# A change to a kernel

A Trainium2 kernel in raw Bass. Each change is traced through the code before it is run; then its result is given, and at the end why.

## The inputs

From the reference program:

~~~python
kernel_name = 'mk_vit_tower_cls_d1_tok_img768_r4_82b0e2'
~~~

The reference program's inputs, by name, type and shape:

~~~text
x: float32 [16, 3, 96, 96]
cls_tok: float32 [1, 1, 192]
L0_tok_ln_gamma: float32 [3840]
L0_tok_ln_beta: float32 [3840]
L0_tok_W: float32 [3840, 192]
L0_tok_b: float32 [192]
L0_attn_qkv_w: float32 [576, 192]
L0_attn_qkv_b: float32 [576]
L0_attn_proj_w: float32 [192, 192]
L0_attn_proj_b: float32 [192]
L0_ffn_in_weight: float32 [768, 192]
L0_ffn_in_bias: float32 [768]
L0_ffn_out_weight: float32 [768, 192]
~~~

## The kernel

This version passes the check below. Parts that the changes do not touch are left out, as marked.

~~~python
from contextlib import ExitStack
import concourse.bass as bass
from concourse import mybir
F32 = mybir.dt.float32
ALU = mybir.AluOpType
ACT = mybir.ActivationFunctionType
AX = mybir.AxisListType
NIMG, CH, IMG, PS = 16, 3, 96, 16
GR = IMG // PS
ROWS = NIMG * GR
N = GR * GR + 1
T = NIMG * N
HID, HALF = 192, 96
NH, D = 12, 16
NSH = 5
FEAT = PS * PS * CH * NSH
NCHUNK = 2 * CH + 2
FFN = 768
NF = FFN // 128
NT = -(-T // 128)
TILES = [(128 * i, min(128, T - 128 * i)) for i in range(NT)]
NPAIR = NIMG // 2
PP = 64 + N
G3 = 3 * N
VW = D + 1
TH = T // 2
EPS = 1e-5
NORM_EPS = 1e-12
SCALE = float(D) ** -0.5
SIM_SCALE = 10.0
LAST_PAIR = [(t0 + n - 1) // (2 * N) for t0, n in TILES]
Y_STEP = [p + 4 for p in LAST_PAIR]
ROOT_STEP = [max(y + 1, NPAIR) for y in Y_STEP]
T_STEP = [r + 1 for r in ROOT_STEP]
STEPS = T_STEP[-1] + 1
UP_BANKS, DOWN_BANKS = (0, 1, 6), (3, 4, 7, 2, 5)
EARLY = NPAIR // 2
MASKED = [(half, hd) for hd in range(6) for half in range(2)]
KCH = [128] * (2 * CH) + [HALF, HALF]
def vit(nc, x, cls_tok, gamma, beta, W, b_tok, qkv_w, qkv_b, proj_w, proj_b, in_w, in_b, out_w, out):
    with ExitStack() as ctx:
        def sb(name, shape):
            return ctx.enter_context(nc.sbuf_tensor(name, shape, F32))
        def sem(name):
            return ctx.enter_context(nc.semaphore(name))
        bank = [ctx.enter_context(nc.psum_tensor(f"bank{i}", [128, 512], F32)) for i in range(8)]
        X = sb("X", [ROWS, CH, PS * IMG])
        XTB = sb("XTB", [ROWS, 2, CH, IMG])
        XTBR = sb("XTBR", [ROWS, GR, 2 * CH, PS])
        XLR = sb("XLR", [ROWS, GR, 2, CH, PS])
        XTS = sb("XTS", [128, 2, NCHUNK, T])
        XT, XS = XTS[:, 0], XTS[:, 1]
        XR = XTS[0:ROWS, 1].rearrange("p k t -> p (k t)")[:, 0:2 * CH * GR * 128].rearrange(
            "p (k w f) -> p k w f", k=2 * CH, w=GR)
        WP = sb("WP", [128, NSH, 2, CH, HID])
        WH = sb("WH", [HALF, 2, HID])
        WE = sb("WE", [128, NCHUNK, HID + 1])
        GN = sb("GN", [128, 2, 2, NSH, CH])
        GP = sb("GP", [128, 2, 2, NSH, CH])
        GH = sb("GH", [HALF, 2, 2])
# ... lines 61 to 63 left out
        R = sb("R", [4, HID])
        IND = sb("IND", [4, NIMG, N])
        neg0 = sb("neg0", [4, 128])
        g1n = sb("g1n", [128, HID])
        BASE = sb("BASE", [128, NT, HID])
# ... lines 69 to 79 left out
        hnT = sb("hnT", [HALF + 1, 2, T])
        eps = sb("eps", [128, 1])
        m10 = sb("m10", [128, 1])
# ... lines 83 to 88 left out
        WQ = sb("WQ", [HALF + 1, 2, 3, HID])
        WO = sb("WO", [HALF + 1, 2, HID])
        WI = sb("WI", [HALF, 2, FFN])
        mask6 = sb("mask6", [HALF, 6])
        mask12 = sb("mask12", [G3, 4, 3])
        qT, kT = (X[:, :, :].rearrange("p c w -> p (c w)")[:, 2 * T * k:2 * T * (k + 1)]
                  .rearrange("p (h t) -> p h t", h=2) for k in range(2))
        K6 = XTS[0:HALF].rearrange("p a k t -> p (a k t)")[:, 0:2 * 6 * T].rearrange(
            "p (h q b j n) -> p h q b j n", h=2, q=2, j=3, n=N)
        VB = sb("VB", [G3, NIMG, 4 * 3, VW])
        mx = sb("mx", [PP, 2, NH])
        Pr = sb("Pr", [PP, 2, NH, N])
        PT = sb("PT", [G3, 2, 4, PP])
        ro = sb("ro", [PP, 2, NH])
        On = sb("On", [PP, 2, HID])
        OT = sb("OT", [HALF + 1, 2, T])
# ... lines 105 to 108 left out
        Y = sb("Y", [128, NT, HID])
        YT = sb("YT", [HALF, 2, T])
        E1 = sb("E1", [G3, 2, 4, 2 * N])
        E2 = sb("E2", [G3, 2, 4, 2 * N])
# ... lines 113 to 117 left out
        hn2 = sb("hn2", [128, NT, HID])
        hn2T = sb("hn2T", [HALF, 2, T])
        hn3 = WP[0:HALF + 1].rearrange("p s e c n -> p (s e c n)")[:, 0:2 * 3 * T].rearrange(
            "p (k b j n) -> p k b j n", k=2, j=3, n=N)
        hT = WP[:, :, :, :, :].rearrange("p s e c n -> p (s e c n)")[:, 0:NF * T].rearrange("p (f t) -> p f t", f=NF)
        res = sb("res", [128, NT, HID])
        S = {}
        for name in (
            "gb_in x0_in x1_in x2_in xtb_in w0_in w1_in w2_in w3_in w4_in wh_in gh_in rows_in qkv_in proj_in "
            "ffnw_in bias_in out_done "
            "pool_step consts_ready wzero masks_ready ones_rows xlr_ready xtb_ready xr_v xr_a xcls_zero vones_ready "
# ... lines 129 to 131 left out
            "emb_mm nvar_ready std_ready h1_ready mv_ready std1_ready hn_ready hnt_mm hnt_sb hn3_early hn3_late q_mm k_mm q_sb k_sb "
            "k6_v k6_a v_mm v_sb "
# ... lines 134 to 145 left out
        def halo_rows(v, k, side):
            if k == 0:
                return v[:, 0 if side == 0 else PS - 1, 1 + side].rearrange("r c n -> c r n")
            return v[0 if side == 0 else PS - 1, :, 3 + side].rearrange("q c n -> c q n")
        def head_rows(half, hd, th):
            return K6[:, half, hd // 3, NIMG // 2 * th:NIMG // 2 * (th + 1), hd % 3, :]
        def tokens(buf, half, th):
            return buf[:, half, TH * th:TH * (th + 1)].rearrange("p (b n) -> p b n", n=N)
        def reorder(c, e):
            return (XR[:, 2 * c + e].rearrange("p w (r h) -> p w r h", h=8),
                    X[:, c, :].rearrange("p (r w h e) -> p e w r h", w=GR, h=8, e=2)[:, e])
        block = ctx.enter_context(nc.Block())
        @block.sync
        def _(sp):
# ... lines 160 to 207 left out
            for i, (t0, n) in enumerate(TILES):
# ... lines 209 to 212 left out
        def _(pool):
            g = nc.gpsimd
            steps = [0]
            def link(ins):
                steps[0] += 1
                ins.then_inc(S["pool_step"], 1)
                pool.wait_ge(S["pool_step"], steps[0])
# ... lines 220 to 224 left out
            def diagonal(m, base, lo, hi):
                v = m[:, :].rearrange("p (a h) -> p a h", h=8)[:, :, lo:hi]
                return g.affine_select(out=v, in_=v, compare_op=ALU.not_equal, fill=1.0, base=-base - lo,
                                       pattern=[[-8, 16], [-1, hi - lo]], channel_multiplier=1)
# ... lines 229 to 241 left out
                g.tensor_copy(XLR[:, 1:GR, 0, c, :], Xc[:, PS - 1:IMG - 1:PS, :]).then_inc(S["xlr_ready"], 1)
                g.tensor_copy(XLR[:, 0, 0, c, :], Xc[:, IMG - 1, :]).then_inc(S["xlr_ready"], 1)
                g.tensor_copy(XLR[:, 0:GR - 1, 1, c, :], Xc[:, PS:IMG:PS, :]).then_inc(S["xlr_ready"], 1)
                g.tensor_copy(XLR[:, GR - 1, 1, c, :], Xc[:, 0, :]).then_inc(S["xlr_ready"], 1)
# ... lines 246 to 260 left out
            link(g.memset(mask12[:, :, :], 1.0))
            link(g.affine_select(out=mask12[:, :, :], in_=mask12[:, :, :], compare_op=ALU.is_ge, fill=0.0, base=0,
                                 pattern=[[0, 4], [-N, 3]], channel_multiplier=1))
            link(g.affine_select(out=mask12[:, :, :], in_=mask12[:, :, :], compare_op=ALU.is_ge, fill=0.0,
                                 base=N - 1, pattern=[[0, 4], [N, 3]], channel_multiplier=-1))
# ... lines 266 to 271 left out
            for b in range(NIMG):
                ins = g.tensor_copy(VB[:, b, :, D], mask12[:, :, :].rearrange("p g j -> p (g j)"))
            ins.then_inc(S["vones_ready"], 1)
            pool.wait_ge(S["vones_ready"], 1)
            g.memset(hnT[HALF:HALF + 1, :, :], 1.0).then_inc(S["ones_rows"], 1)
            g.memset(OT[HALF:HALF + 1, 1, :], 1.0).then_inc(S["ones_rows"], 1)
        @block.scalar
        def _(act):
            a = nc.scalar
            def evac_xt(k, hf):
                src = bank[2 * (k % 2) + hf][0:KCH[k], 0:3 * ROWS].rearrange("p (w h b) -> p w h b", w=3, h=GR)
                dst = XT[0:KCH[k], k, :].rearrange("p (b n) -> p n b", n=N)[:, 1:N, :]\
                    .rearrange("p (h w) b -> p w h b", w=GR)[:, 3 * hf:3 * hf + 3]
                return dst, src
# ... lines 286 to 320 left out
            def std_of(dst, src, scale, done):
                a.activation(dst, src, ACT.Sqrt, bias=eps[0:dst.shape[0], :], scale=scale).then_inc(done, 1)
            act.wait_ge(S["consts_ready"], 9)
            def mask_rows(buf, half, hd, th, done):
                a.activation(head_rows(half, hd, th), tokens(buf, half, th), ACT.Copy, scale=mask6[:, hd:hd + 1])\
                 .then_inc(done, 1)
            def from_transposed(dst, i, src):
                t0, n = TILES[i]
                return a.activation(dst[:, :, t0:t0 + n],
                                    src[0:HALF, 0:256].rearrange("p (k t) -> p k t", k=2)[:, :, 0:n], ACT.Copy)
            def rows_out(i):
                act.wait_ge(S["hnt_mm"], i + 1)
                from_transposed(hnT[0:HALF], i, bank[i % 2]).then_inc(S["hnt_sb"], 1)
            def queries_out(th):
                for half in range(2):
                    act.wait_ge(S["q_mm"], 2 * th + half + 1)
                    a.activation(qT[:, half, TH * th:TH * (th + 1)], bank[(5, 6, 3, 4)[2 * th + half]][0:HALF, 0:TH],
                                 ACT.Copy).then_inc(S["q_sb"], 1)
            for i in range(NT + 1):
                if i >= 1:
# ... lines 341 to 361 left out
                if i == NT - 1:
                    for q in range(3):
                        rows_out(q)
            for i in range(3, NT):
                rows_out(i)
            queries_out(0)
            act.wait_ge(S["masks_ready"], 3)
            act.wait_ge(S["k_sb"], 2)
            for half, hd in MASKED[8:]:
                mask_rows(kT, half, hd, 0, S["k6_a"])
            queries_out(1)
            for i in range(STEPS):
# ... lines 374 to 383 left out
                if i < EARLY:
                    act.wait_ge(S["k_sb"], 4)
                    mask_rows(kT, *MASKED[8 + i], 1, S["k6_a"])
                    if i < 3:
                        a.activation(hn3[:, :, NIMG // 2:NIMG, i, :],
                                     hnT[:, :, TH:T].rearrange("p k (b n) -> p k b n", n=N), ACT.Copy)\
                         .then_inc(S["hn3_late"], 1)
# ... lines 391 to 417 left out
            act.wait_ge(S["yt_sb"], 3)
            for half, hd in MASKED[8:]:
                mask_rows(YT, half, hd, 0, S["t6_a"])
            WIf = WI[:, :, :].rearrange("p k f -> p (k f)")
            for i in range(STEPS):
                if i < NPAIR:
                    act.wait_ge(S["s2_mm"], i + 1)
                    if i >= 2:
                        act.wait_ge(S["e2_ready"], i - 1)
                    a.activation(E1[:, i % 2], bank[i % 2][0:G3, 0:8 * N].rearrange("p (g t) -> p g t", g=4),
                                 ACT.Exp, bias=m10[0:G3, :], scale=SIM_SCALE).then_inc(S["e1_ready"], 1)
                if i < 3:
                    act.wait_ge(S["wt_mm"], 4 + i)
                    a.activation(WIf[:, 512 * i:512 * (i + 1)], bank[(4, 6, 7)[i]][0:HALF, :], ACT.Copy)\
# ... lines 432 to 442 left out
                for k in range(NT):
                    if i == T_STEP[k]:
                        act.wait_ge(S["hn2t_mm"], k + 1)
                        from_transposed(hn2T, k, bank[(5, 2)[k % 2]]).then_inc(S["hn2t_sb"], 1)
# ... lines 447 to 453 left out
        def _(dve):
            v = nc.vector
            steps = [0]
            def link(ins):
                steps[0] += 1
                ins.then_inc(S["dve_step"], 1)
                dve.wait_ge(S["dve_step"], steps[0])
# ... lines 461 to 469 left out
                v.tensor_copy(dst, src).then_inc(S["xr_v"], 1)
# ... lines 471 to 548 left out
            def mask_rows(buf, half, hd, th, done):
                v.tensor_scalar(head_rows(half, hd, th), tokens(buf, half, th), mask6[:, hd:hd + 1], None, ALU.mult)\
                 .then_inc(done, 1)
            for th in range(2):
# ... lines 553 to 556 left out
                if th == 0:
                    dve.wait_ge(S["masks_ready"], 3)
                    dve.wait_ge(S["k_sb"], 2)
                    for half, hd in MASKED[:8]:
                        mask_rows(kT, half, hd, 0, S["k6_v"])
            dve.wait_ge(S["hnt_sb"], NT)
            dve.wait_ge(S["ones_rows"], 2)
            for j in range(3):
                v.tensor_copy(hn3[:, :, 0:NIMG // 2, j, :], hnT[:, :, 0:TH].rearrange("p k (b n) -> p k b n", n=N))\
                 .then_inc(S["hn3_early"], 1)
            def normalise(p, src, done):
                o = src[0:PP, 0:NH * VW].rearrange("p (h d) -> p h d", d=VW)
                link(v.reciprocal(ro[:, p % 2], o[:, :, D]))
                v.tensor_tensor(On[:, p % 2].rearrange("p (h d) -> p h d", d=D), o[:, :, 0:D],
                                ro[:, p % 2].unsqueeze(2).to_broadcast([PP, NH, D]), ALU.mult).then_inc(done, 1)
            for i in range(STEPS):
                if i < NPAIR:
# ... lines 574 to 580 left out
                    dve.wait_ge(S["vones_ready"], 1)
                    dve.wait_ge(S["v_mm"], i + 1)
                    for bb in range(2):
                        ins = v.tensor_tensor(
                            VB[:, 2 * i + bb, :, 0:D],
                            bank[5][0:G3, HID * bb:HID * (bb + 1)].rearrange("p (h d) -> p h d", d=D),
                            mask12[:, :, :].rearrange("p g j -> p (g j)").unsqueeze(2).to_broadcast([G3, 12, D]),
                            ALU.mult)
                    ins.then_inc(S["v_sb"], 1)
                if i < EARLY:
                    dve.wait_ge(S["k_sb"], 4)
                    for half, hd in MASKED[2 * i:2 * i + 2]:
                        mask_rows(kT, half, hd, 1, S["k6_v"])
                if 2 <= i < NPAIR + 2:
# ... lines 595 to 598 left out
                    normalise(p, bank[3], S["on_ready"])
# ... lines 600 to 614 left out
            dve.wait_ge(S["s_mm"], EARLY)
            dve.wait_ge(S["yt_sb"], 3)
            for half, hd in MASKED[:8]:
                mask_rows(YT, half, hd, 0, S["t6_v"])
            for i in range(STEPS):
                if i < NPAIR:
                    dve.wait_ge(S["e1_ready"], i + 1)
                    if i >= 2:
                        dve.wait_ge(S["pv2_mm"], i - 1)
                    v.scalar_tensor_tensor(out=E2[:, i % 2].rearrange("p g t -> p (g t)"),
                                           in0=bank[i % 2][0:G3, 0:8 * N], scalar=0.0,
                                           in1=E1[:, i % 2].rearrange("p g t -> p (g t)"),
                                           op0=ALU.is_ge, op1=ALU.mult).then_inc(S["e2_ready"], 1)
                if i < EARLY:
                    dve.wait_ge(S["s_mm"], NPAIR)
                    dve.wait_ge(S["yt_sb"], NT)
                    for half, hd in MASKED[3 * i:3 * i + 3]:
                        mask_rows(YT, half, hd, 1, S["t6_v"])
                if 2 <= i < NPAIR + 2:
# ... lines 634 to 637 left out
                    normalise(p, bank[3], S["on2_ready"])
# ... lines 639 to 654 left out
        def _(pe):
# ... lines 656 to 703 left out
            def emb(i, ks):
                t0, n = TILES[i]
                for k in ks:
                    ins = t.matmul(bank[i][0:n, 0:HID + 1], XT[0:KCH[k], k, t0:t0 + n], WE[0:KCH[k], k, :],
                                   start=k == 0, stop=k == NCHUNK - 1)
                return ins
# ... lines 710 to 720 left out
            def base(i, dst, c0):
                t0, n = TILES[i]
                return t.matmul(dst[0:n, c0:c0 + HID], IND[:, :, :].rearrange("p b n -> p (b n)")[:, t0:t0 + n], R[:, :],
                                start=True, stop=True)
# ... lines 725 to 751 left out
            def to_features(src, i, dst):
                n = TILES[i][1]
                for kh in range(2):
                    ins = t.transpose(dst[0:HALF, 128 * kh:128 * kh + n], src[0:n, i, HALF * kh:HALF * (kh + 1)],
                                      ident[0:n, 0:n])
                return ins
            def queries_keys(th):
                for qk, done in ((1, S["k_mm"]), (0, S["q_mm"])):
                    for half in range(2):
                        dst = bank[((5, 6, 3, 4), (7, 2, 6, 7))[qk][2 * th + half]][0:HALF, 0:TH]
                        for kh in range(2):
                            K = HALF + kh
                            ins = t.matmul(dst, WQ[0:K, kh, qk, HALF * half:HALF * (half + 1)],
                                           hnT[0:K, kh, TH * th:TH * (th + 1)], start=kh == 0, stop=kh == 1)
                        ins.then_inc(done, 1)
            def to_feature_rows(i):
                pe.wait_ge(S["hn_ready"], i + 1)
                if i >= 2:
                    pe.wait_ge(S["hnt_sb"], i - 1)
                to_features(hn, i, bank[i % 2]).then_inc(S["hnt_mm"], 1)
            for i in range(3):
# ... lines 773 to 778 left out
            for i in range(3, NT):
# ... lines 780 to 783 left out
            queries_keys(1)
            def value_rows(p):
                pe.wait_ge(*((S["hn3_early"], 3) if p < EARLY else (S["hn3_late"], 3)))
                if p >= 1:
                    pe.wait_ge(S["v_sb"], p)
                for bb in range(2):
                    b = 2 * p + bb
                    for kh in range(2):
                        K = HALF + kh
                        ins = t.matmul(bank[5][0:G3, HID * bb:HID * (bb + 1)],
                                       hn3[0:K, kh, b].rearrange("p j n -> p (j n)"),
                                       WQ[0:K, kh, 2, :], start=kh == 0, stop=kh == 1)
                return ins
            def rows_of(bb):
                return 64 if bb == 0 else N
            def scores(p):
                for half in range(2):
                    for bb in range(2):
                        b, M = 2 * p + bb, rows_of(bb)
                        ins = t.matmul(bank[p % 2][64 * bb:64 * bb + M, 6 * N * half:6 * N * (half + 1)],
                                       qT[:, half, N * b:N * b + M],
                                       K6[:, half, :, b].rearrange("p q j n -> p q (j n)"),
                                       start=True, stop=True)
                return ins
            def values(p, weights, dst):
                for g in range(4):
                    for bb in range(2):
                        o = dst[64 * bb:64 * bb + rows_of(bb), 0:NH * VW].rearrange(
                            "p (h j q d) -> p h q j d", h=2, j=3, q=2)[:, g // 2, g % 2]
                        ins = t.matmul(o, weights(g, bb),
                                       VB[:, 2 * p + bb, 3 * g:3 * g + 3, :].rearrange("p j d -> p (j d)"),
                                       start=True, stop=True)
                return ins
            def out_features(p, dst):
                for kh in range(2):
                    ins = t.transpose(dst[0:HALF, 128 * kh:128 * kh + PP], On[:, p % 2, HALF * kh:HALF * (kh + 1)],
                                      ident[0:PP, 0:PP])
                return ins
            def project(i):
                t0, n = TILES[i]
                for kh in range(2):
                    K = HALF + kh
                    ins = t.matmul(bank[6 + i % 2][0:n, 0:HID], OT[0:K, kh, t0:t0 + n], WO[0:K, kh, :],
                                   start=kh == 0, stop=kh == 1)
                return ins
# ... lines 829 to 831 left out
            for i in range(STEPS):
                if i < NPAIR:
# ... lines 834 to 839 left out
                    value_rows(i).then_inc(S["v_mm"], 1)
# ... lines 841 to 862 left out
                if 2 <= i <= NPAIR + 1:
                    p = i - 2
                    pe.wait_ge(S["pt_sb"], p + 1)
                    pe.wait_ge(S["v_sb"], p + 1)
                    if p >= 1:
                        pe.wait_ge(S["on_ready"], p)
                    values(p, lambda g, bb: PT[:, p % 2, g, 64 * bb:64 * bb + rows_of(bb)], bank[3])\
                        .then_inc(S["pv_mm"], 1)
# ... lines 871 to 883 left out
                for k in range(NT):
                    if i == T_STEP[k]:
# ... lines 886 to 888 left out
                        else:
                            pe.wait_ge(S["v_sb"], NPAIR)
                            pe.wait_ge(S["pt_sb"], NPAIR)
                        to_features(Y, k, bank[(5, 2)[k % 2]]).then_inc(S["yt_mm"], 1)
            pe.wait_ge(S["ffnw_in"], 32)
# ... lines 894 to 901 left out
            pe.wait_ge(S["t6_v"], 8)
            pe.wait_ge(S["t6_a"], 4)
            for i in range(STEPS):
                if i < NPAIR:
                    if i >= 2:
                        pe.wait_ge(S["e2_ready"], i - 1)
                    if i == EARLY:
                        pe.wait_ge(S["t6_v"], 20)
                    for g in range(4):
                        half, par = divmod(g, 2)
                        for bb in range(2):
                            cols = slice(N * (2 * i + bb), N * (2 * i + bb + 1))
                            ins = t.matmul(bank[i % 2][0:G3, N * (2 * g + bb):N * (2 * g + bb + 1)],
                                           K6[:, half, par, 2 * i + bb].rearrange("p j n -> p (j n)"), YT[:, half, cols],
                                           start=True, stop=True)
                    ins.then_inc(S["s2_mm"], 1)
                if 2 <= i <= NPAIR + 1:
# ... lines 919 to 922 left out
                    values(p, lambda g, bb: E2[:, p % 2, g, N * bb:N * bb + rows_of(bb)], bank[3])\
                        .then_inc(S["pv2_mm"], 1)
# ... lines 925 to 940 left out
                for k in range(NT):
                    if i == T_STEP[k]:
# ... lines 943 to 945 left out
                        to_features(hn2, k, bank[(5, 2)[k % 2]]).then_inc(S["hn2t_mm"], 1)
# ... lines 947 to 962 left out
_INS = ["x", "cls_tok", "L0_tok_ln_gamma", "L0_tok_ln_beta", "L0_tok_W", "L0_tok_b", "L0_attn_qkv_w",
        "L0_attn_qkv_b", "L0_attn_proj_w", "L0_attn_proj_b", "L0_ffn_in_weight", "L0_ffn_in_bias",
        "L0_ffn_out_weight"]
def kernel(**inputs):
# ... lines 967 to 972 left out
    for name in _INS:
        a = _np.ascontiguousarray(inputs[name])
        arrays[f"in_{name}"] = a
        args.append(nc.dram_tensor(f"in_{name}", a.shape, _mybir.dt.from_np(a.dtype), kind="ExternalInput").ap())
    args.append(nc.dram_tensor("out_0", (NIMG, N, HID), F32, kind="ExternalOutput").ap())
# ... lines 978 to 981 left out
~~~

## The check

Each version is built for the chip and then run in the instruction-level simulator with its race detector on. The run must end, and the outputs must be finite and agree with the reference within bounds. A version can fail by a data race, a semaphore race, a deadlock, NaN or inf, wrong values, a read of memory that it has not written, or a refusal by the build. The simulator fills memory that was never written with NaN and refuses most reads of bytes that still belong to an earlier tile.

## Change 1, to the kernel above

~~~diff
--- before.py
+++ after.py
@@ -33,7 +33,9 @@
 ROOT_STEP = [max(y + 1, NPAIR) for y in Y_STEP]
 T_STEP = [r + 1 for r in ROOT_STEP]
 STEPS = T_STEP[-1] + 1
-UP_BANKS, DOWN_BANKS = (0, 1, 6), (3, 4, 7, 2, 5)
+UP_BANKS, DOWN_BANKS = (0, 2, 6), (3, 4, 7, 1, 5)
+GROUPS = [(0, 6, 2), (6, 10, 3), (10, NIMG, NT)]
+AHEAD = 2
 EARLY = NPAIR // 2
 MASKED = [(half, hd) for hd in range(6) for half in range(2)]
 KCH = [128] * (2 * CH) + [HALF, HALF]
@@ -90,12 +92,13 @@
         WO = sb("WO", [HALF + 1, 2, HID])
         WI = sb("WI", [HALF, 2, FFN])
         mask6 = sb("mask6", [HALF, 6])
-        mask12 = sb("mask12", [G3, 4, 3])
         qT, kT = (X[:, :, :].rearrange("p c w -> p (c w)")[:, 2 * T * k:2 * T * (k + 1)]
                   .rearrange("p (h t) -> p h t", h=2) for k in range(2))
         K6 = XTS[0:HALF].rearrange("p a k t -> p (a k t)")[:, 0:2 * 6 * T].rearrange(
             "p (h q b j n) -> p h q b j n", h=2, q=2, j=3, n=N)
-        VB = sb("VB", [G3, NIMG, 4 * 3, VW])
+        V2 = XTS[0:PP].rearrange("p a k t -> p (a k t)")[:, 2 * 6 * T:2 * 6 * T + NPAIR * NH * VW].rearrange(
+            "p (i h d) -> p i h d", i=NPAIR, h=NH)
+        VB = sb("VB", [G3, NIMG, 3, 4 * VW])
         mx = sb("mx", [PP, 2, NH])
         Pr = sb("Pr", [PP, 2, NH, N])
         PT = sb("PT", [G3, 2, 4, PP])
@@ -108,8 +111,8 @@
         rn = sb("rn", [128, NT, NH])
         Y = sb("Y", [128, NT, HID])
         YT = sb("YT", [HALF, 2, T])
-        E1 = sb("E1", [G3, 2, 4, 2 * N])
-        E2 = sb("E2", [G3, 2, 4, 2 * N])
+        E1 = sb("E1", [PP, 2, NH * N])
+        E2 = sb("E2", [PP, 3, NH * N])
         h2 = sb("h2", [128, NT, HID])
         bn2 = sb("bn2", [128, NT, 6])
         mv2 = sb("mv2", [128, NT, 2])
@@ -117,20 +120,18 @@
         rstd2 = sb("rstd2", [128, NT])
         hn2 = sb("hn2", [128, NT, HID])
         hn2T = sb("hn2T", [HALF, 2, T])
-        hn3 = WP[0:HALF + 1].rearrange("p s e c n -> p (s e c n)")[:, 0:2 * 3 * T].rearrange(
-            "p (k b j n) -> p k b j n", k=2, j=3, n=N)
         hT = WP[:, :, :, :, :].rearrange("p s e c n -> p (s e c n)")[:, 0:NF * T].rearrange("p (f t) -> p f t", f=NF)
         res = sb("res", [128, NT, HID])
         S = {}
         for name in (
             "gb_in x0_in x1_in x2_in xtb_in w0_in w1_in w2_in w3_in w4_in wh_in gh_in rows_in qkv_in proj_in "
             "ffnw_in bias_in out_done "
-            "pool_step consts_ready wzero masks_ready ones_rows xlr_ready xtb_ready xr_v xr_a xcls_zero vones_ready "
+            "pool_step consts_ready wzero masks_ready ones_rows xlr_ready xtb_ready xr_v xr_a xcls_zero "
             "dve_step act_step "
             "placed_mm placed cnt_done xt_mm xt_evac_v xt_evac_a xs_a weff weff_a xs_sum sq_mm gp_own sums_mm "
             "sums_sb g1_mm g1_sb base_mm base_sb wt_mm wt_a "
-            "emb_mm nvar_ready std_ready h1_ready mv_ready std1_ready hn_ready hnt_mm hnt_sb hn3_early hn3_late q_mm k_mm q_sb k_sb "
-            "k6_v k6_a v_mm v_sb "
+            "emb_mm nvar_ready std_ready h1_ready mv_ready std1_ready hn_ready hnt_mm hnt_sb vb_zero vb0_in vb1_in v2_ones v2_mm v2_sb q_mm k_mm q_sb k_sb "
+            "k6_v k6_a "
             "s_mm p_sub p_exp pt_mm pt_sb pv_mm on_ready ot_mm ot_sb "
             "y_mm ysq_ready ss_ready nrm_ready y_ready yt_mm yt_sb t6_v t6_a wo_sb wi_sb ysb_ready "
             "s2_mm e1_ready e2_ready pv2_mm on2_ready ot2_mm ot2_sb "
@@ -147,10 +148,14 @@
             if k == 0:
                 return v[:, 0 if side == 0 else PS - 1, 1 + side].rearrange("r c n -> c r n")
             return v[0 if side == 0 else PS - 1, :, 3 + side].rearrange("q c n -> c q n")
-        def head_rows(half, hd, th):
-            return K6[:, half, hd // 3, NIMG // 2 * th:NIMG // 2 * (th + 1), hd % 3, :]
-        def tokens(buf, half, th):
-            return buf[:, half, TH * th:TH * (th + 1)].rearrange("p (b n) -> p b n", n=N)
+        def head_rows(half, hd, b0, b1):
+            return K6[:, half, hd // 3, b0:b1, hd % 3, :]
+        def tokens(buf, half, b0, b1):
+            return buf[:, half, N * b0:N * b1].rearrange("p (b n) -> p b n", n=N)
+        def pair_values(b, c0):
+            return b[0:PP, c0:c0 + HID].rearrange("p (g j d) -> p g j d", g=4, j=3)
+        def v2_rows(p):
+            return V2[:, p, :, 0:D].rearrange("p (j g) d -> p g j d", g=4)
         def reorder(c, e):
             return (XR[:, 2 * c + e].rearrange("p w (r h) -> p w r h", h=8),
                     X[:, c, :].rearrange("p (r w h e) -> p e w r h", w=GR, h=8, e=2)[:, e])
@@ -205,6 +210,15 @@
             sp.dma_start(inbr[:, :], in_b.rearrange("(f p) -> f p", p=128)).then_inc(S["bias_in"], 16)
             sp.dma_start(inw[:, :, :], in_w.rearrange("(f p) n -> p f n", p=128)).then_inc(S["ffnw_in"], 16)
             sp.dma_start(w2[:, :, :], out_w.rearrange("(f p) n -> p f n", p=128)).then_inc(S["ffnw_in"], 16)
+            sp.wait_ge(S["vb_zero"], 1)
+            for th in range(2):
+                sp.wait_ge(S["v2_sb"], EARLY * (th + 1))
+                for j in range(3):
+                    for bb in range(2):
+                        b0 = NIMG // 2 * th + bb
+                        sp.dma_start(VB[N * j:N * (j + 1), b0:NIMG // 2 * (th + 1):2, j, :],
+                                     V2[64 * bb:64 * bb + N, EARLY * th:EARLY * (th + 1), 4 * j:4 * (j + 1), :]
+                                     .rearrange("p i h d -> p i (h d)")).then_inc(S[f"vb{th}_in"], 16)
             for i, (t0, n) in enumerate(TILES):
                 sp.wait_ge(S["res_ready"], i + 1)
                 sp.dma_start(out_v[t0:t0 + n, :], res[0:n, i, :]).then_inc(S["out_done"], 16)
@@ -258,23 +272,20 @@
                                  pattern=[[-D, 2], [-2 * D, 3]], channel_multiplier=1))
             g.affine_select(out=v6, in_=v6, compare_op=ALU.is_ge, fill=0.0, base=D - 1,
                             pattern=[[D, 2], [2 * D, 3]], channel_multiplier=-1).then_inc(S["masks_ready"], 1)
-            link(g.memset(mask12[:, :, :], 1.0))
-            link(g.affine_select(out=mask12[:, :, :], in_=mask12[:, :, :], compare_op=ALU.is_ge, fill=0.0, base=0,
-                                 pattern=[[0, 4], [-N, 3]], channel_multiplier=1))
-            link(g.affine_select(out=mask12[:, :, :], in_=mask12[:, :, :], compare_op=ALU.is_ge, fill=0.0,
-                                 base=N - 1, pattern=[[0, 4], [N, 3]], channel_multiplier=-1))
             for n, (k, into, rows) in enumerate(((2, 0, 128), (3, 1, 128), (4, 0, 128), (5, 1, 128), (7, 6, HALF))):
                 pool.wait_ge(S["xs_a"], k + 1)
                 if n in (2, 3):
                     pool.wait_ge(S["xs_sum"], n - 1)
                 g.tensor_tensor(XS[0:rows, into, :], XS[0:rows, into, :], XS[0:rows, k, :], ALU.add)\
                  .then_inc(S["xs_sum"], 1)
-            for b in range(NIMG):
-                ins = g.tensor_copy(VB[:, b, :, D], mask12[:, :, :].rearrange("p g j -> p (g j)"))
-            ins.then_inc(S["vones_ready"], 1)
-            pool.wait_ge(S["vones_ready"], 1)
+            pool.wait_ge(S["xs_sum"], 5)
+            g.memset(VB[:, :, :, :], 0.0).then_inc(S["vb_zero"], 1)
+            pool.wait_ge(S["vb_zero"], 1)
             g.memset(hnT[HALF:HALF + 1, :, :], 1.0).then_inc(S["ones_rows"], 1)
             g.memset(OT[HALF:HALF + 1, 1, :], 1.0).then_inc(S["ones_rows"], 1)
+            pool.wait_ge(S["ones_rows"], 2)
+            pool.wait_ge(S["sq_mm"], 3 * NT)
+            g.memset(V2[:, :, :, D], 1.0).then_inc(S["v2_ones"], 1)
         @block.scalar
         def _(act):
             a = nc.scalar
@@ -321,8 +332,8 @@
             def std_of(dst, src, scale, done):
                 a.activation(dst, src, ACT.Sqrt, bias=eps[0:dst.shape[0], :], scale=scale).then_inc(done, 1)
             act.wait_ge(S["consts_ready"], 9)
-            def mask_rows(buf, half, hd, th, done):
-                a.activation(head_rows(half, hd, th), tokens(buf, half, th), ACT.Copy, scale=mask6[:, hd:hd + 1])\
+            def mask_rows(buf, half, hd, images, done):
+                a.activation(head_rows(half, hd, *images), tokens(buf, half, *images), ACT.Copy, scale=mask6[:, hd:hd + 1])\
                  .then_inc(done, 1)
             def from_transposed(dst, i, src):
                 t0, n = TILES[i]
@@ -337,6 +348,9 @@
                     a.activation(qT[:, half, TH * th:TH * (th + 1)], bank[(5, 6, 3, 4)[2 * th + half]][0:HALF, 0:TH],
                                  ACT.Copy).then_inc(S["q_sb"], 1)
             for i in range(NT + 1):
+                if i == NT - 1:
+                    for q in range(2):
+                        rows_out(q)
                 if i >= 1:
                     n = TILES[i - 1][1]
                     act.wait_ge(S["mv_ready"], i)
@@ -359,17 +373,27 @@
                     n = TILES[i][1]
                     act.wait_ge(S["nvar_ready"], i + 1)
                     std_of(std[0:n, i:i + 1], nvar[0:n, i:i + 1], -1.0, S["std_ready"])
-                if i == NT - 1:
-                    for q in range(3):
-                        rows_out(q)
+            rows_out(2)
+            queries_out(0)
             for i in range(3, NT):
                 rows_out(i)
-            queries_out(0)
             act.wait_ge(S["masks_ready"], 3)
             act.wait_ge(S["k_sb"], 2)
             for half, hd in MASKED[8:]:
-                mask_rows(kT, half, hd, 0, S["k6_a"])
+                mask_rows(kT, half, hd, (0, NIMG // 2), S["k6_a"])
             queries_out(1)
+            def mask_group(g):
+                b0, b1, tiles = GROUPS[g]
+                act.wait_ge(S["yt_sb"], tiles)
+                act.wait_ge(S["s_mm"], b1 // 2)
+                for half, hd in MASKED[8:]:
+                    mask_rows(YT, half, hd, (b0, b1), S["t6_a"])
+            def weigh(p):
+                act.wait_ge(S["s2_mm"], p + 1)
+                if p >= 2:
+                    act.wait_ge(S["e2_ready"], p - 1)
+                a.activation(E1[:, p % 2], bank[p % 2][0:PP, 0:NH * N], ACT.Exp, bias=m10[0:PP, :],
+                             scale=SIM_SCALE).then_inc(S["e1_ready"], 1)
             for i in range(STEPS):
                 if 1 <= i <= NPAIR:
                     p = i - 1
@@ -383,11 +407,9 @@
                     a.activation(Pr[:, i % 2], Pr[:, i % 2], ACT.Exp, scale=SCALE).then_inc(S["p_exp"], 1)
                 if i < EARLY:
                     act.wait_ge(S["k_sb"], 4)
-                    mask_rows(kT, *MASKED[8 + i], 1, S["k6_a"])
-                    if i < 3:
-                        a.activation(hn3[:, :, NIMG // 2:NIMG, i, :],
-                                     hnT[:, :, TH:T].rearrange("p k (b n) -> p k b n", n=N), ACT.Copy)\
-                         .then_inc(S["hn3_late"], 1)
+                    mask_rows(kT, *MASKED[8 + i], (NIMG // 2, NIMG), S["k6_a"])
+                    act.wait_ge(S["v2_mm"], EARLY + i + 1)
+                    a.activation(v2_rows(EARLY + i), pair_values(bank[5], 0), ACT.Copy).then_inc(S["v2_sb"], 1)
                 if 3 <= i < NPAIR + 3:
                     p = i - 3
                     act.wait_ge(S["ot_mm"], p + 1)
@@ -415,20 +437,20 @@
                     if i == T_STEP[k]:
                         act.wait_ge(S["yt_mm"], k + 1)
                         from_transposed(YT, k, bank[(5, 2)[k % 2]]).then_inc(S["yt_sb"], 1)
-            act.wait_ge(S["yt_sb"], 3)
-            for half, hd in MASKED[8:]:
-                mask_rows(YT, half, hd, 0, S["t6_a"])
+                if i == T_STEP[1] + 1:
+                    mask_group(0)
+                if i >= STEPS - AHEAD:
+                    weigh(i - (STEPS - AHEAD))
             WIf = WI[:, :, :].rearrange("p k f -> p (k f)")
-            for i in range(STEPS):
+            for i in range(AHEAD, STEPS):
+                if i - AHEAD + 1 < len(GROUPS):
+                    mask_group(i - AHEAD + 1)
                 if i < NPAIR:
-                    act.wait_ge(S["s2_mm"], i + 1)
-                    if i >= 2:
-                        act.wait_ge(S["e2_ready"], i - 1)
-                    a.activation(E1[:, i % 2], bank[i % 2][0:G3, 0:8 * N].rearrange("p (g t) -> p g t", g=4),
-                                 ACT.Exp, bias=m10[0:G3, :], scale=SIM_SCALE).then_inc(S["e1_ready"], 1)
-                if i < 3:
-                    act.wait_ge(S["wt_mm"], 4 + i)
-                    a.activation(WIf[:, 512 * i:512 * (i + 1)], bank[(4, 6, 7)[i]][0:HALF, :], ACT.Copy)\
+                    weigh(i)
+                if i < AHEAD + 3:
+                    c = i - AHEAD
+                    act.wait_ge(S["wt_mm"], 4 + c)
+                    a.activation(WIf[:, 512 * c:512 * (c + 1)], bank[(4, 6, 7)[c]][0:HALF, :], ACT.Copy)\
                      .then_inc(S["wi_sb"], 1)
                 if 3 <= i < NPAIR + 3:
                     p = i - 3
@@ -443,7 +465,7 @@
                 for k in range(NT):
                     if i == T_STEP[k]:
                         act.wait_ge(S["hn2t_mm"], k + 1)
-                        from_transposed(hn2T, k, bank[(5, 2)[k % 2]]).then_inc(S["hn2t_sb"], 1)
+                        from_transposed(hn2T, k, bank[(5, 1)[k % 2]]).then_inc(S["hn2t_sb"], 1)
             for th in range(2):
                 for f in range(NF):
                     q = NF * th + f
@@ -546,8 +568,8 @@
                                                 in1=st[0:n, i, 1:2], op0=ALU.mult, op1=ALU.subtract))
                     v.tensor_scalar(nvar[0:n, i:i + 1], nvar[0:n, i:i + 1], 0.0, None, ALU.min)\
                      .then_inc(S["nvar_ready"], 1)
-            def mask_rows(buf, half, hd, th, done):
-                v.tensor_scalar(head_rows(half, hd, th), tokens(buf, half, th), mask6[:, hd:hd + 1], None, ALU.mult)\
+            def mask_rows(buf, half, hd, images, done):
+                v.tensor_scalar(head_rows(half, hd, *images), tokens(buf, half, *images), mask6[:, hd:hd + 1], None, ALU.mult)\
                  .then_inc(done, 1)
             for th in range(2):
                 for half in range(2):
@@ -558,17 +580,32 @@
                     dve.wait_ge(S["masks_ready"], 3)
                     dve.wait_ge(S["k_sb"], 2)
                     for half, hd in MASKED[:8]:
-                        mask_rows(kT, half, hd, 0, S["k6_v"])
-            dve.wait_ge(S["hnt_sb"], NT)
-            dve.wait_ge(S["ones_rows"], 2)
-            for j in range(3):
-                v.tensor_copy(hn3[:, :, 0:NIMG // 2, j, :], hnT[:, :, 0:TH].rearrange("p k (b n) -> p k b n", n=N))\
-                 .then_inc(S["hn3_early"], 1)
-            def normalise(p, src, done):
-                o = src[0:PP, 0:NH * VW].rearrange("p (h d) -> p h d", d=VW)
-                link(v.reciprocal(ro[:, p % 2], o[:, :, D]))
-                v.tensor_tensor(On[:, p % 2].rearrange("p (h d) -> p h d", d=D), o[:, :, 0:D],
-                                ro[:, p % 2].unsqueeze(2).to_broadcast([PP, NH, D]), ALU.mult).then_inc(done, 1)
+                        mask_rows(kT, half, hd, (0, NIMG // 2), S["k6_v"])
+                    dve.wait_ge(S["v2_ones"], 1)
+                    for p in range(EARLY):
+                        dve.wait_ge(S["v2_mm"], p + 1)
+                        v.tensor_copy(v2_rows(p), pair_values(bank[3 + p // 2], HID * (p % 2))).then_inc(S["v2_sb"], 1)
+            def normalise(parts, p, done):
+                for b, p0, p1 in parts:
+                    ins = v.reciprocal(ro[p0:p1, p % 2], bank[b][p0:p1, 0:NH * VW].rearrange("p (h d) -> p h d", d=VW)[:, :, D])
+                link(ins)
+                for b, p0, p1 in parts:
+                    o = bank[b][p0:p1, 0:NH * VW].rearrange("p (h d) -> p h d", d=VW)
+                    ins = v.tensor_tensor(On[p0:p1, p % 2].rearrange("p (h d) -> p h d", d=D), o[:, :, 0:D],
+                                          ro[p0:p1, p % 2].unsqueeze(2).to_broadcast([p1 - p0, NH, D]), ALU.mult)
+                ins.then_inc(done, 1)
+            def mask_group(g):
+                b0, b1, tiles = GROUPS[g]
+                dve.wait_ge(S["yt_sb"], tiles)
+                dve.wait_ge(S["s_mm"], b1 // 2)
+                for half, hd in MASKED[:8]:
+                    mask_rows(YT, half, hd, (b0, b1), S["t6_v"])
+            def drop(p):
+                dve.wait_ge(S["e1_ready"], p + 1)
+                if p >= 3:
+                    dve.wait_ge(S["pv2_mm"], p - 2)
+                v.scalar_tensor_tensor(out=E2[:, p % 3], in0=bank[p % 2][0:PP, 0:NH * N], scalar=0.0,
+                                       in1=E1[:, p % 2], op0=ALU.is_ge, op1=ALU.mult).then_inc(S["e2_ready"], 1)
             for i in range(STEPS):
                 if i < NPAIR:
                     dve.wait_ge(S["s_mm"], i + 1)
@@ -578,25 +615,16 @@
                         dve.wait_ge(S["pt_mm"], i - 1)
                     v.tensor_tensor(Pr[:, i % 2], s3, mx[:, i % 2].unsqueeze(2).to_broadcast([PP, NH, N]),
                                     ALU.subtract).then_inc(S["p_sub"], 1)
-                    dve.wait_ge(S["vones_ready"], 1)
-                    dve.wait_ge(S["v_mm"], i + 1)
-                    for bb in range(2):
-                        ins = v.tensor_tensor(
-                            VB[:, 2 * i + bb, :, 0:D],
-                            bank[5][0:G3, HID * bb:HID * (bb + 1)].rearrange("p (h d) -> p h d", d=D),
-                            mask12[:, :, :].rearrange("p g j -> p (g j)").unsqueeze(2).to_broadcast([G3, 12, D]),
-                            ALU.mult)
-                    ins.then_inc(S["v_sb"], 1)
                 if i < EARLY:
                     dve.wait_ge(S["k_sb"], 4)
                     for half, hd in MASKED[2 * i:2 * i + 2]:
-                        mask_rows(kT, half, hd, 1, S["k6_v"])
+                        mask_rows(kT, half, hd, (NIMG // 2, NIMG), S["k6_v"])
                 if 2 <= i < NPAIR + 2:
                     p = i - 2
                     dve.wait_ge(S["pv_mm"], p + 1)
                     if p >= 2:
                         dve.wait_ge(S["ot_mm"], p - 1)
-                    normalise(p, bank[3], S["on_ready"])
+                    normalise([(3, 0, PP)], p, S["on_ready"])
                 for k, (t0, n) in enumerate(TILES):
                     if i == T_STEP[k]:
                         dve.wait_ge(S["nrm_ready"], k + 1)
@@ -612,30 +640,21 @@
                         dve.wait_ge(S["ysq_ready"], k + 1)
                         v.tensor_reduce(ss[0:n, k], ysq[0:n, k % 2].rearrange("p (h d) -> p h d", d=D), AX.X, ALU.add)\
                          .then_inc(S["ss_ready"], 1)
-            dve.wait_ge(S["s_mm"], EARLY)
-            dve.wait_ge(S["yt_sb"], 3)
-            for half, hd in MASKED[:8]:
-                mask_rows(YT, half, hd, 0, S["t6_v"])
-            for i in range(STEPS):
+                if i == T_STEP[1] + 1:
+                    mask_group(0)
+                if i >= STEPS - AHEAD:
+                    drop(i - (STEPS - AHEAD))
+            for i in range(AHEAD, STEPS):
+                if i - AHEAD + 1 < len(GROUPS):
+                    mask_group(i - AHEAD + 1)
                 if i < NPAIR:
-                    dve.wait_ge(S["e1_ready"], i + 1)
-                    if i >= 2:
-                        dve.wait_ge(S["pv2_mm"], i - 1)
-                    v.scalar_tensor_tensor(out=E2[:, i % 2].rearrange("p g t -> p (g t)"),
-                                           in0=bank[i % 2][0:G3, 0:8 * N], scalar=0.0,
-                                           in1=E1[:, i % 2].rearrange("p g t -> p (g t)"),
-                                           op0=ALU.is_ge, op1=ALU.mult).then_inc(S["e2_ready"], 1)
-                if i < EARLY:
-                    dve.wait_ge(S["s_mm"], NPAIR)
-                    dve.wait_ge(S["yt_sb"], NT)
-                    for half, hd in MASKED[3 * i:3 * i + 3]:
-                        mask_rows(YT, half, hd, 1, S["t6_v"])
+                    drop(i)
                 if 2 <= i < NPAIR + 2:
                     p = i - 2
                     dve.wait_ge(S["pv2_mm"], p + 1)
                     if p >= 2:
                         dve.wait_ge(S["ot2_mm"], p - 1)
-                    normalise(p, bank[3], S["on2_ready"])
+                    normalise([(3, 0, N), (2, 64, PP)], p, S["on2_ready"])
                 for k, (t0, n) in enumerate(TILES):
                     if i == T_STEP[k]:
                         dve.wait_ge(S["std2_ready"], k + 1)
@@ -769,6 +788,15 @@
                 if i >= 2:
                     pe.wait_ge(S["hnt_sb"], i - 1)
                 to_features(hn, i, bank[i % 2]).then_inc(S["hnt_mm"], 1)
+            def rows_of(bb):
+                return 64 if bb == 0 else N
+            def pair_v(p, dst, c0):
+                for kh in range(2):
+                    for bb in range(2):
+                        K, M, t0 = HALF + kh, rows_of(bb), N * (2 * p + bb)
+                        ins = t.matmul(dst[64 * bb:64 * bb + M, c0:c0 + HID], hnT[0:K, kh, t0:t0 + M], WQ[0:K, kh, 2, :],
+                                       start=kh == 0, stop=kh == 1)
+                return ins
             for i in range(3):
                 to_feature_rows(i)
             pe.wait_ge(S["ones_rows"], 2)
@@ -776,26 +804,16 @@
             pe.wait_ge(S["wt_a"], 6)
             pe.wait_ge(S["hnt_sb"], 3)
             queries_keys(0)
+            pe.wait_ge(S["hn_ready"], NT)
+            for p in range(EARLY):
+                pair_v(p, bank[3 + p // 2], HID * (p % 2)).then_inc(S["v2_mm"], 1)
             for i in range(3, NT):
                 to_feature_rows(i)
             pe.wait_ge(S["hnt_sb"], NT)
             pe.wait_ge(S["k_sb"], 1)
             pe.wait_ge(S["q_sb"], 2)
+            pe.wait_ge(S["v2_sb"], EARLY)
             queries_keys(1)
-            def value_rows(p):
-                pe.wait_ge(*((S["hn3_early"], 3) if p < EARLY else (S["hn3_late"], 3)))
-                if p >= 1:
-                    pe.wait_ge(S["v_sb"], p)
-                for bb in range(2):
-                    b = 2 * p + bb
-                    for kh in range(2):
-                        K = HALF + kh
-                        ins = t.matmul(bank[5][0:G3, HID * bb:HID * (bb + 1)],
-                                       hn3[0:K, kh, b].rearrange("p j n -> p (j n)"),
-                                       WQ[0:K, kh, 2, :], start=kh == 0, stop=kh == 1)
-                return ins
-            def rows_of(bb):
-                return 64 if bb == 0 else N
             def scores(p):
                 for half in range(2):
                     for bb in range(2):
@@ -805,14 +823,30 @@
                                        K6[:, half, :, b].rearrange("p q j n -> p q (j n)"),
                                        start=True, stop=True)
                 return ins
-            def values(p, weights, dst):
+            def values(p):
                 for g in range(4):
                     for bb in range(2):
-                        o = dst[64 * bb:64 * bb + rows_of(bb), 0:NH * VW].rearrange(
+                        o = bank[3][64 * bb:64 * bb + rows_of(bb), 0:NH * VW].rearrange(
                             "p (h j q d) -> p h q j d", h=2, j=3, q=2)[:, g // 2, g % 2]
-                        ins = t.matmul(o, weights(g, bb),
-                                       VB[:, 2 * p + bb, 3 * g:3 * g + 3, :].rearrange("p j d -> p (j d)"),
-                                       start=True, stop=True)
+                        ins = t.matmul(o, PT[:, p % 2, g, 64 * bb:64 * bb + rows_of(bb)],
+                                       VB[:, 2 * p + bb, :, VW * g:VW * (g + 1)], start=True, stop=True)
+                return ins
+            def similarities(p):
+                for half in range(2):
+                    for bb in range(2):
+                        b, M = 2 * p + bb, rows_of(bb)
+                        ins = t.matmul(bank[p % 2][64 * bb:64 * bb + M, 6 * N * half:6 * N * (half + 1)],
+                                       YT[:, half, N * b:N * b + M],
+                                       K6[:, half, :, b].rearrange("p q j n -> p q (j n)"), start=True, stop=True)
+                return ins
+            def values2(p):
+                for k in range(NH):
+                    g, j = divmod(k, 3)
+                    c0 = VW * (6 * (g // 2) + 2 * j + g % 2)
+                    for bb in range(2):
+                        a0, a1 = 64 * bb, 64 * bb + N
+                        ins = t.matmul(bank[3 - bb][a0:a1, c0:c0 + VW], E2[a0:a1, p % 3, N * k:N * (k + 1)],
+                                       V2[a0:a1, p, 4 * j + g, :], start=True, stop=True)
                 return ins
             def out_features(p, dst):
                 for kh in range(2):
@@ -837,7 +871,10 @@
                         pe.wait_ge(S["k6_v"], 16)
                         pe.wait_ge(S["k6_a"], 8)
                     scores(i).then_inc(S["s_mm"], 1)
-                    value_rows(i).then_inc(S["v_mm"], 1)
+                    if i < EARLY:
+                        if i:
+                            pe.wait_ge(S["v2_sb"], EARLY + i)
+                        pair_v(EARLY + i, bank[5], 0).then_inc(S["v2_mm"], 1)
                 if i == 3:
                     pe.wait_ge(S["proj_in"], 16)
                     pe.wait_ge(S["k_sb"], 4)
@@ -863,11 +900,10 @@
                 if 2 <= i <= NPAIR + 1:
                     p = i - 2
                     pe.wait_ge(S["pt_sb"], p + 1)
-                    pe.wait_ge(S["v_sb"], p + 1)
+                    pe.wait_ge(S[f"vb{p // EARLY}_in"], 16 * 6)
                     if p >= 1:
                         pe.wait_ge(S["on_ready"], p)
-                    values(p, lambda g, bb: PT[:, p % 2, g, 64 * bb:64 * bb + rows_of(bb)], bank[3])\
-                        .then_inc(S["pv_mm"], 1)
+                    values(p).then_inc(S["pv_mm"], 1)
                 if 3 <= i < NPAIR + 3:
                     p = i - 3
                     pe.wait_ge(S["on_ready"], p + 1)
@@ -887,9 +923,14 @@
                         if k >= 2:
                             pe.wait_ge(S["yt_sb"], k - 1)
                         else:
-                            pe.wait_ge(S["v_sb"], NPAIR)
+                            pe.wait_ge(S["v2_sb"], NPAIR)
                             pe.wait_ge(S["pt_sb"], NPAIR)
                         to_features(Y, k, bank[(5, 2)[k % 2]]).then_inc(S["yt_mm"], 1)
+                if i >= STEPS - AHEAD:
+                    if i == STEPS - AHEAD:
+                        pe.wait_ge(S["t6_v"], 8)
+                        pe.wait_ge(S["t6_a"], 4)
+                    similarities(i - (STEPS - AHEAD)).then_inc(S["s2_mm"], 1)
             pe.wait_ge(S["ffnw_in"], 32)
             pe.wait_ge(S["ysq_ready"], NT)
             pe.wait_ge(S["ot_sb"], NPAIR)
@@ -899,29 +940,21 @@
                                   inw[:, f, HALF * kh:HALF * (kh + 1)], ident[:, :])
                 if q % 4 == 3:
                     ins.then_inc(S["wt_mm"], 1)
-            pe.wait_ge(S["t6_v"], 8)
-            pe.wait_ge(S["t6_a"], 4)
-            for i in range(STEPS):
+            for i in range(AHEAD, STEPS):
                 if i < NPAIR:
-                    if i >= 2:
-                        pe.wait_ge(S["e2_ready"], i - 1)
-                    if i == EARLY:
-                        pe.wait_ge(S["t6_v"], 20)
-                    for g in range(4):
-                        half, par = divmod(g, 2)
-                        for bb in range(2):
-                            cols = slice(N * (2 * i + bb), N * (2 * i + bb + 1))
-                            ins = t.matmul(bank[i % 2][0:G3, N * (2 * g + bb):N * (2 * g + bb + 1)],
-                                           K6[:, half, par, 2 * i + bb].rearrange("p j n -> p (j n)"), YT[:, half, cols],
-                                           start=True, stop=True)
-                    ins.then_inc(S["s2_mm"], 1)
+                    pe.wait_ge(S["e2_ready"], i - 1)
+                    groups = sum(b0 < 2 * i + 2 for b0, _, _ in GROUPS)
+                    pe.wait_ge(S["t6_v"], 8 * groups)
+                    pe.wait_ge(S["t6_a"], 4 * groups)
+                    similarities(i).then_inc(S["s2_mm"], 1)
                 if 2 <= i <= NPAIR + 1:
                     p = i - 2
                     pe.wait_ge(S["e2_ready"], p + 1)
                     if p >= 1:
                         pe.wait_ge(S["on2_ready"], p)
-                    values(p, lambda g, bb: E2[:, p % 2, g, N * bb:N * bb + rows_of(bb)], bank[3])\
-                        .then_inc(S["pv2_mm"], 1)
+                    else:
+                        pe.wait_ge(S["yt_sb"], NT)
+                    values2(p).then_inc(S["pv2_mm"], 1)
                 if 3 <= i < NPAIR + 3:
                     p = i - 3
                     pe.wait_ge(S["on2_ready"], p + 1)
@@ -943,7 +976,7 @@
                         pe.wait_ge(S["hn2_ready"], k + 1)
                         if k >= 2:
                             pe.wait_ge(S["hn2t_sb"], k - 1)
-                        to_features(hn2, k, bank[(5, 2)[k % 2]]).then_inc(S["hn2t_mm"], 1)
+                        to_features(hn2, k, bank[(5, 1)[k % 2]]).then_inc(S["hn2t_mm"], 1)
             for th in range(2):
                 pe.wait_ge(S["hn2t_sb"], 3 if th == 0 else NT)
                 for f in range(NF):
~~~

### Trace

1. Hunks in order.
- Constants: UP_BANKS and DOWN_BANKS swap 1 and 2; GROUPS and AHEAD=2 are new.
- Buffers: mask12 and hn3 go. V2 aliases XTS, VB becomes [111,16,3,68], E1 [101,2,444], E2 [101,3,444].
- Semaphores: v2_mm, v2_sb, v2_ones, vb_zero, vb0_in, vb1_in replace the value and hn3 ones.
- Helpers take image ranges; pair_values and v2_rows are new.
- sync: twelve DMAs V2→VB. Pool: VB zeroed, V2 ones.
- scalar: rows_out moved; mask_group, weigh, V2 copies from bank 5; hn2T from banks (5,1).
- vector: four V2 copies from banks 3 and 4; normalise in parts; mask_group, drop.
- tensor: pair_v, similarities, values2 into banks 3 and 2; two similarities moved into the first loop.

2. Numbers: N=37, T=592, NT=5, PP=101, EARLY=4, LAST_PAIR=1,3,5,6,7, Y_STEP=5,7,9,10,11, ROOT_STEP=8,8,10,11,12, T_STEP=9,9,11,12,13, STEPS=14. The moved steps are 12 and 13.

3. Does V2 overlay live XTS bytes? It covers flat 7104 to 8736 of 9472, after K6. XS starts at 4736, so these are XS chunks 4 to 6. Pool reads 4 and 5 in its sums, and `pool.wait_ge(S["xs_sum"], 5)` precedes. Chunk 6 feeds the square matmuls, and `pool.wait_ge(S["sq_mm"], 3 * NT)` precedes the ones. The vector engine waits `v2_ones` before its copies, and the scalar copies follow v2_mm 5, hence v2_sb 4. The increments of sq_mm are left out, so that the count of 15 is reached cannot be confirmed.

4. Are value indices consistent? pair_values reads columns as (g j d); v2_rows stores head slot 4j+g. The DMA sends slots 4j..4j+3 of 37 token rows to partitions 37j, group j, 68 columns. `VB[:, 2*p+bb, :, VW*g:VW*(g+1)]` gives [111,3,17], zero off its block. In values2, k=3g+j lands at 17*(6*(g//2)+2j+g%2), the column that `values` uses. E2 rows are keys and columns queries; the similarity is symmetric. Agreed.

5. VB ordering: SP waits vb_zero 1 and v2_sb 4 or 8. Each half has six DMAs on its own semaphore, and tensor waits 96, the full count. Could v2_sb 4 be met by scalar increments? Scalar needs v2_mm 5, which tensor issues after `pe.wait_ge(S["v2_sb"], EARLY)`. Only the four vector increments can meet it.

6. Groups: images 0–5 end at column 222 ≤ 256 (two tiles); 6–9 at 370 ≤ 384; the rest need all five. Both engines mask group 0 at i=10, after yt_sb reaches 2 at step 9; tensor needs t6_v 8, t6_a 4 at step 12. At i=2 the sum gives 1 group, at i=3 2, at i=5 3, matching pairs. s_mm b1//2 protects K6 from the earlier scores. The counts close.

7. E1/E2 reuse: weigh(2) waits e2_ready 1, drop(3) waits pv2_mm 1, similarities(2) waits e2_ready 1. These cover E1 slot 0, E2 slot 0 and bank 0. No cycle shows among steps 12, 13 and the second loop: similarities, weigh, drop and values2 each need an earlier one. The WI evacuations move to i=2,3,4; whether a tensor wait on wi_sb before out_features(0) asks for more than the evacuations then done lies in left-out lines.

8. Row tiles: values2 uses operand rows 0–36 and 64–100. `bank[3 - bb]` sends them to different banks, avoiding the collision between row tiles that the Trainium skill's PSUM page describes. Bank 2 was last read through yt_sb, and `pe.wait_ge(S["yt_sb"], NT)` closes that. Normalise reads only 0–36 of bank 3 and 64–100 of bank 2; On rows 37–63 keep finite values from the first loop.

9. FFN bank swap: hn2T now uses (5,1), bank 2 becomes an up bank and bank 1 a down bank. Bank 1 was last read by drop(7), before vector makes hn2. Bank 2 was last read by normalise(7), also before. The swap is symmetric.

10. pair_v for pairs 0–3: `pair_v(p, bank[3 + p // 2], HID * (p % 2)).then_inc(S["v2_mm"], 1)`. Banks: 3,3,4,4; columns 0 and 192. hn_ready 5 frees the emb banks, hnt_sb 3 covers token columns to 296, and M=64 and M=37 write separate quadrants, so the starts do not harm the open sums. The pair at column 192 clears bits, not data, of a finished group.

11. May vector read a bank while tensor still writes it? Vector runs `dve.wait_ge(S["v2_mm"], p + 1)` then `tensor_copy(v2_rows(p), pair_values(bank[3 + p // 2], HID * (p % 2)))`. At p=0 the wait is met by pair 0 alone. Vector then reads bank 3, partitions 0–100, columns 0–191. Tensor has no wait between pair 0 and pair 1, whose four matmuls write bank 3, the same partitions, columns 192–383. The bytes are disjoint, but the bank and all four quadrants are shared. The Trainium skill's PSUM page states that a TensorE write and a VectorE read of one bank and quadrant collide even at disjoint columns, and that the hardware does not arbitrate. Bank 4 repeats this with p=2 and p=3.

12. Does anything else order them? Vector first does eight mask_rows, which may delay it, but they hold no wait on pair 1. They start once k_sb is 2, while tensor still runs queries and then sixteen fp32 matmuls, so overlap is plausible. The later pairs differ: `pe.wait_ge(S["v2_sb"], EARLY + i)` separates each reuse of bank 5. Nothing comparable stands in the first four.

13. Weighing: layouts, semaphore counts and reuse of slots close on printed lines; sq_mm and wi_sb rest on left-out lines. The unclosed access is the vector copy of pair 0 from bank 3 against the matmuls of pair 1 in that bank, repeated in bank 4 with p=2 and p=3. The forecast is a PSUM bank conflict, uncertain only as to whether the check counts disjoint columns and whether the two overlap.

Verdict before the run: it fails with a data race (chance of passing: 42 in 100).

### Result

The version failed with a data race.

~~~text
PsumBankConflict: PSUM bank conflict (core 0): DVE READ(bank3) and the earlier PE WRITE(bank3) both use PSUM bank 3, partitions 0-31, and nothing orders them: the earlier instruction is PE instruction #183 and engine DVE is only synchronized with PE instructions through #180.
Prior Instruction I-1347 :  PE Matmult out=[dt.float32@bank3_set+192:[[512, 64], [1, 192]]] in=[dt.float32@WQ_set+960:[[1152, 97], [1, 192]], dt.float32@hnT_set+666:[[1184, 97], [1, 64]]] start_tensor_calc=False stop_tensor_calc=True tile_size=(128, 64) tile_position=(0, 0) 
Current Instruction I-800 : DVE TensorCopy wait:S[v2_mm]>=1 out=[dt.float32@XTS_set+7104:[[9472, 101], [17, 4], [68, 3], [1, 16]]] in=[dt.float32@bank3_set:[[512, 101], [1, 192]]]  update:S[v2_sb]++1
~~~

## Trying a fix

Step 11 found this: instruction #183 is pair 1's matmul to bank 3, column 192 (hnT offset 666 = 592 + 74); `v2_mm` >= 1 orders the copy only through #180. Each copy needs both pairs of its bank: counts 2, 2, 4, 4. Bank 5 already waits.

~~~diff
--- before.py
+++ after.py
@@ -584,5 +584,5 @@
                     dve.wait_ge(S["v2_ones"], 1)
                     for p in range(EARLY):
-                        dve.wait_ge(S["v2_mm"], p + 1)
+                        dve.wait_ge(S["v2_mm"], 2 * (p // 2) + 2)
                         v.tensor_copy(v2_rows(p), pair_values(bank[3 + p // 2], HID * (p % 2))).then_inc(S["v2_sb"], 1)
             def normalise(parts, p, done):
~~~

Counts 2 and 4 come after the last writes to banks 3 and 4, and `queries_keys(1)` reuses them only after `v2_sb` 4. Tensor issues the four pairs without a wait on vector between them, so the larger counts add no cycle. The remaining risk is a second fault that the early stop hid: the `wi_sb` waits in left-out lines, or a bank use around the two moved similarities. The printed counts close, so passing is more likely. Chance of passing: 80 in 100.

The patched version passed the check.

The pass confirms that waiting for 2, 2, 4, 4 closes the conflict, and that the larger counts bring no deadlock or second fault in the simulator; the patched version was not run on a chip. The patch cures the fault. It gives up the overlap of the first copy of each bank with the matmuls of the second pair there, which is the conflicting access itself. The change otherwise stays whole.

## Why change 1 failed

The rule that decides the case is on the Trainium skill's PSUM page: a TensorE write and a VectorE read of one bank and quadrant must be kept apart, disjoint columns included.

Before the change, `value_rows` filled bank 5 with one pair, the increment of `v_mm` followed both images, and `pe.wait_ge(S["v_sb"], p)` held back the next pair.

By that page a chip would be harmed when the accesses overlap: `PSUM_COLLISION`, and a colliding reader mostly gets wrong data.

The trace in hindsight. The forecast of the trace was right, and step 11 decided it.

Step 13 left open whether the check counts disjoint columns, and whether the two accesses overlap. The message settles the first, since the columns it prints are disjoint. On the second it says only "nothing orders them": for the check the missing order is enough, and whether the two overlap in time is not shown. Bank 4, named in step 11 as a repeat, is not in the message; the patched version closes it with the wait for 4.

Steps 3 and 7 rested on left-out lines for `sq_mm` and `wi_sb`; the pass of the patched version shows no fault there in the simulator.

To carry over. When several matmul results are packed into one PSUM bank at different columns, check that the wait before each read by another engine covers every matmul into that bank and quadrant that is not ordered after the read, not only those that write the columns read.
